# A change to a kernel

A Trainium2 kernel in raw Bass. Each change is traced through the code before it is run; then its result is given, and at the end why.

## The inputs

From the reference program:

~~~python
kernel_name = 'mk_flamingo_gated_d1_seqx_r4_1cbab5'
~~~

The reference program's inputs, by name, type and shape:

~~~text
x: float32 [2, 1024, 256]
ctx_1024: float32 [2, 64, 256]
g_xattn: float32 [1]
g_ffn: float32 [1]
L0_xattn_Wq: float32 [256, 1024]
L0_xattn_Wk: float32 [256, 1024]
L0_xattn_Wv: float32 [256, 1024]
L0_xattn_Wo: float32 [1024, 256]
L0_xattn_bo: float32 [256]
L0_ffn_gate_w: float32 [256, 8]
L0_ffn_w1: float32 [8, 256, 1024]
L0_ffn_b1: float32 [8, 1024]
L0_ffn_w2: float32 [8, 1024, 256]
L0_ffn_b2: float32 [8, 256]
~~~

## The kernel

This version passes the check below. Parts that the changes do not touch are left out, as marked.

~~~python
import concourse.bass as bass
from concourse import mybir
from contextlib import ExitStack
def gated_cross_attention_moe_kernel(nc, x, xT, ctx_tokens, g_xattn, g_ffn, Wq, Wk, Wv, Wo, bo,
                                     gate_w, w1, b1, w2, b2, out):
    f32 = mybir.dt.float32
    f32r = mybir.dt.float32r
    u32 = mybir.dt.uint32
    i32 = mybir.dt.int32
    ALU = mybir.AluOpType
    ACT = mybir.ActivationFunctionType
    AX = mybir.AxisListType.X
    ds = bass.ds
    P = 128
    B, M, D = ctx_tokens.shape
    S = out.shape[0] // B
# ... lines 17 to 22 left out
    TB = S // P
    KD = D // P
    NP = HD // P
    NF = F // P
    HM = H * M
    CH = 512
    NCH = S // CH
    BANK = 512
    NQ = B * TOP
# ... lines 32 to 35 left out
    def x_block(b, t0, t1):
        first = next(n for n, (part, u0, u1) in enumerate(_X_BLOCKS) if part == b and u0 <= t0 and t1 <= u1)
# ... lines 38 to 40 left out
    out_rows = out.rearrange("(b p t) d -> p b t d", b=B, t=TB)
    cursor = [(nc.sbuf_base + 63) // 64 * 64]
    def place(name, shape, dtype=f32, at=None):
        size = 4
        for n in shape[1:]:
            size *= n
        offset = cursor[0] if at is None else at[0]
        t = nc.alloc_sbuf_tensor_at(name, shape, dtype, offset=offset)
        (cursor if at is None else at)[0] = offset + (size + 31) // 32 * 32
        return t
# ... lines 51 to 59 left out
    ve_p = place("ve_p", [P, TB])
    nu_p = place("nu_p", [P, TB])
    ve_x = place("ve_x", [P, NT])
    ve_y = place("ve_y", [P, NT])
    dm = place("dm", [P, TB])
    nu = place("nu", [P, TB])
# ... lines 66 to 91 left out
    bo_rows = place("bo_rows", [M, D])
    warm_w = place("warm_w", [P, P])
    warm = place("warm", [1, 2])
    b2_rows = place("b2_rows", [E, D])
    mixT = place("mixT", [E, P])
    cursor[0] = (cursor[0] + 63) // 64 * 64
    first = [cursor[0]]
    wk_sb = place("wk_sb", [P, KD, HD], at=first)
    wv_sb = place("wv_sb", [P, KD, HD], at=first)
    wo_sb = place("wo_sb", [P, NP, D], at=first)
    wqT = place("wqT", [P, NP, D], at=first)
    kT_sb = place("kT_sb", [P, NP, B, M], at=first)
    vT_sb = place("vT_sb", [P, NP, B, M], at=first)
    ctx_sb = place("ctx_sb", [P, D], at=first)
    ctxT = place("ctxT", [P, KD, P], at=first)
    XT0, XT1 = 6, 14
    raw_home = [cursor[0]]
    xs = [place("xs0", [P, XT1 - XT0, KD, P], at=raw_home)]
    spread = [place("spread0", [P, 2, P, TB - XT0], at=raw_home)]
    assert raw_home[0] <= cursor[0] + 2 * KD * HD * 4
    spread_home = [cursor[0] + 3 * KD * HD * 4]
    spread.append(place("spread1", [P, 2, P, NT - TB], at=spread_home))
    assert spread_home[0] <= cursor[0] + 4 * KD * HD * 4
    first2 = [cursor[0]]
    stage_w1 = [place("stage_w1_0", [P, KD, F], at=first2)]
    stage_w2 = [place("stage_w2_0", [P, NF, D], at=first2)]
    w1_hi = place("w1_hi", [P, KD, F], f32r, at=first2)
    w1_lo = place("w1_lo", [P, KD, F], f32r, at=first2)
    w2_hi = [place("w2_hi_0", [P, NF, D], f32r, at=first2)]
    w2_lo = [place("w2_lo_0", [P, NF, D], f32r, at=first2)]
    w1_home = first2[0] - 4 * KD * F * 4
    first3 = [first2[0]]
    traw_home = [first2[0]]
    oT = place("oT", [P, KD, S], at=first2)
    yb = place("yb", [P, 2, D], at=first3)
    xs.append(place("xs1", [P, NT - XT1, KD, P], at=first3))
    assert first3[0] <= first2[0]
    HF = F // 2
# ... lines 130 to 136 stand in the diff
    a_hi = place("a_hi", [P, KD, B * HM], f32r, at=second)
    a_lo = place("a_lo", [P, KD, B * HM], f32r, at=second)
    vw = place("vw", [P, B * NP, 2 * D], f32r, at=second)
    sx_home = [second[0]]
    sx = place("sx", [P, 2, HM], at=second)
    third = [second[0]]
    pT_hi = place("pT_hi", [P, 2, NP, P], f32r, at=second)
    pT_lo = place("pT_lo", [P, 2, NP, P], f32r, at=second)
    xT_hi = place("xT_hi", [P, 2, KD, P], f32r, at=second)
    xT_lo = place("xT_lo", [P, 2, KD, P], f32r, at=second)
    xn = place("xn", [P, 2, D], at=second)
    yT_home = second[0]
    yT_hi = place("yT_hi", [P, KD, NT * P], f32r, at=second)
    yT_lo = place("yT_lo", [P, KD, NT * P], f32r, at=second)
    t_hi = place("t_hi", [P, 4, CH], f32r, at=second)
    t_lo = place("t_lo", [P, 4, CH], f32r, at=second)
    late_home = [second2[0]]
    stage_w1.append(place("stage_w1_1", [P, KD, F], at=second2))
    stage_w2.append(place("stage_w2_1", [P, NF, D], at=second2))
    wx_lo = [place("wx_lo_0", [P, NB, HF], f32r, at=late_home)]
    snap_late = place("snap_2", [P, CH], at=late_home)
    assert late_home[0] <= second2[0]
    wx_hi.append(place("wx_hi_1", [P, NB, HF], f32r, at=second2))
    snap.append(place("snap_1", [P, CH], at=second2))
    w2_hi.append(place("w2_hi_1", [P, NF, D], f32r, at=second2))
    w2_lo.append(place("w2_lo_1", [P, NF, D], f32r, at=second2))
    h_hi = place("h_hi", [P, 4, CH], f32r, at=second2)
    traw = [place("traw_0", [P, 4, CH], at=second2), place("traw_1", [P, 4, CH], at=traw_home)]
    assert second2[0] <= sx_home[0]
    gel = place("gel", [P, 4, CH], at=sx_home)
    assert sx_home[0] <= third[0]
    h_lo = place("h_lo", [P, 4, CH], f32r, at=third)
    wx_lo.append(place("wx_lo_1", [P, NB, HF], f32r, at=third))
    assert third[0] <= yT_home
    snap.append(snap_late)
    def as_f32(ap):
        return ap.bitcast(f32)
    stack = ExitStack()
    with stack:
        ps = stack.enter_context(nc.psum_tensor("ps", [P, 8, BANK], f32))
# ... lines 177 to 185 left out
        mixT_done, mixT_ready, b2_done, b2_added = (sem(n) for n in ("mixT_done", "mixT_ready", "b2_done", "b2_added"))
# ... lines 187 to 212 left out
        h_done, gelu_done, hhi_ready, hlo_ready, w2_done = (
            sem(n) for n in ("h_done", "gelu_done", "hhi_ready", "hlo_ready", "w2_done"))
        prod_done, snap_done, csum_done = (sem(n) for n in ("prod_done", "snap_done", "csum_done"))
        sum_ready, wx_hi_done, wx_lo_done = (sem(n) for n in ("sum_ready", "wx_hi_done", "wx_lo_done"))
        w2x_hi_done, w2x_lo_done, hhi_by_act = (sem(n) for n in ("w2x_hi_done", "w2x_lo_done", "hhi_by_act"))
        t_raw, t_hi_done, t_lo_done = (sem(n) for n in ("t_raw", "t_hi_done", "t_lo_done"))
        FREE_BANKS, FREE_GELS, FREE_SPLITS = 2, 4, 4
# ... lines 220 to 229 left out
        UNITS = NF // 2
        LAST = (NQ - 1) * UNITS - 1
        N0 = NCH * NF
        TURN, FINAL = UNITS, 2 * UNITS
        ALPHA, BETA, DELTA, SPARE = 4, 5, 6, 7
        A11, A12, A22, S1, S2, S3, S4 = range(NB)
        T1, T3, T2, T4 = range(4)
        C11, C22, C12, C21 = range(4)
        WX_ORDER = [A22, A11, A12, S1, S3, S2, S4]
# ... lines 239 to 247 left out
        def columns(b, col):
            return ds((b * NCH + chunk_of(b, col)) * CH, CH)
        def part_of(i):
            return {C11: (0, 0), C22: (1, 1), C12: (0, 1), C21: (1, 0)}[i]
# ... lines 252 to 254 left out
        def h_of(g, i):
            return N0 + 4 * g + i
        def products(g, k):
            return NB * g + k
# ... lines 259 to 262 left out
        def raw_block(w, blk):
            k, half = {A11: (0, 0), A12: (1, 0), A22: (1, 1), S1: (1, 1), S3: (0, 1), S2: (0, 0), S4: (1, 0)}[blk]
            return w[:, k, half * HF:(half + 1) * HF]
        T_END = NT - CH // P
        TILE_HOME = [(2, 0), (2, D), (3, 0), (SPARE, 0)]
        def tile_acc(j):
            bank, c0 = TILE_HOME[j]
            return ps[:, bank, c0:c0 + D]
        def back_bank(pair):
            return (DELTA, BETA, DELTA, BETA, BETA, DELTA)[pair]
        def sum_is_through(eng, b, c):
            if b == 0:
                eng.wait_ge(w2_done, FREE_SPLITS + h_of(TURN - 1, (C21, C12)[c]) + 1)
            else:
                eng.wait_ge(w2_done, FREE_SPLITS + h_of(LAST, 0) + 2)
                eng.wait_ge(oTT_done, TB // 2)
        oT0_ready, oT1_ready, oTT_done, x2_done, stored = (
            sem(n) for n in ("oT0_ready", "oT1_ready", "oTT_done", "x2_done", "stored"))
# ... lines 281 to 286 left out
        GRP_BANK = dict(zip(groups, [0, 1, 2, 3, 4, 5, 6, 0, 1, 2, 3, 4, 6, 4, 5, 0, 6] + [0, 1] * len(LATE)))
# ... lines 288 to 309 left out
        X_PARTS = [(0, TB // 2), (TB // 2, TB), (TB, NT)]
        X_BY_DVE = X_PARTS[1][0]
        SPREAD_PARTS = [(XT0, TB), (TB, NT)]
# ... lines 313 to 321 left out
        def wait_pos(eng, s, v):
            if v > 0:
                eng.wait_ge(s, v)
        block = stack.enter_context(nc.Block())
        @block.sync
        def _(sp):
            def load_x(i, b, t0, t1):
                sp.dma_start(xt[:, b * TB + t0:b * TB + t1, :], x_block(b, t0, t1)).then_inc(ld_x[i], 16)
# ... lines 330 to 332 left out
            load_x(1, 0, 2, TB // 2)
# ... lines 334 to 339 left out
            load_x(2, 0, TB // 2, TB)
            sp.dma_start(wo_sb[:, :, :], Wo.rearrange("(k p) n -> p k n", p=P)).then_inc(ld_wo, 16)
            sp.dma_start(bo_rows[:, :], bo.rearrange("(o n) -> o n", o=1).broadcast_to([M, D])).then_inc(ld_bo, 16)
            load_x(3, 1, 0, TB)
# ... lines 344 to 359 left out
            for q in range(NQ):
# ... lines 361 to 363 left out
                elif q == TOP:
# ... lines 365 to 378 left out
                if q == NQ - 1:
                    sp.wait_ge(w2x_lo_done, counted(q, 0, 2))
                sp.dma_start(stage_w2[stage][:, :, :],
                             w2[ds(e, 1), :, :].rearrange("o (k p) n -> p (o k) n", p=P)).then_inc(staged_w2[stage], 16)
            for i in range(T_END // 2):
                b, t = i * 2 // TB, i * 2 % TB
                sp.wait_ge(x2_done, i + 1)
                sp.dma_start(out_rows[:, b, t:t + 2, :], xt[:, i * 2:i * 2 + 2, :]).then_inc(stored, 16)
            sp.wait_ge(tile_ready, 1)
            sp.dma_start(out_rows[:, B - 1, T_END - TB:T_END - TB + 2, :], xt[:, T_END:T_END + 2, :]).then_inc(stored, 16)
            for t in range(T_END + 2, NT):
                sp.wait_ge(tile_ready, t - T_END)
                sp.dma_start(out_rows[:, B - 1, t - TB:t - TB + 1, :], xt[:, t:t + 1, :]).then_inc(stored, 16)
            sp.wait_ge(stored, 16 * (NT // 2 + 1))
        @block.gpsimd
        def _(pool):
# ... lines 395 to 462 left out
            for t in range(TB, NT):
# ... lines 464 to 468 left out
                pool.wait_ge(xc_ready, NT + t - TB)
# ... lines 470 to 472 left out
        def _(act):
# ... lines 474 to 476 left out
            def y_high(t, bank, c0, until):
                act.wait_ge(yT_done, until)
                for k in range(KD):
                    last = nc.scalar.activation(yT_hi[:, k, t * P:(t + 1) * P],
                                                ps[:, bank, c0 + k * P:c0 + (k + 1) * P],
                                                ACT.Copy, accum_out=ysum[:, k, t:t + 1])
# ... lines 483 to 486 left out
            def w1_high(half):
                cols = slice(half * F // 2, (half + 1) * F // 2)
                act.wait_ge(staged_half[half], 16)
                nc.scalar.activation(w1_hi[:, :, cols], stage_w1[0][:, :, cols], ACT.Copy).then_inc(w_hi_done, 1)
            def w2_high(half):
# ... lines 492 to 494 left out
                nc.scalar.activation(w2_hi[0][:, rows, :], stage_w2[0][:, rows, :], ACT.Copy,
# ... lines 496 to 500 left out
            def group(kind, i):
                n = number[(kind, i)]
                bank = ps[:, GRP_BANK[(kind, i)], :]
                if kind in ("kT", "vT"):
                    act.wait_ge(grp_done, n + 1)
                    dst = kT_sb if kind == "kT" else vT_sb
                    nc.scalar.activation(dst[:, 4 * i:4 * i + 4, :, :].rearrange("p m b j -> p (m b j)"), bank, ACT.Copy,
                                         scale=SCALE if kind == "kT" else 1.0).then_inc(grp_act, 1)
                if kind == "A":
                    act.wait_ge(grp_done, n + 1)
                    nc.scalar.activation(a_part(a_hi, i), bank.rearrange("p (m b x) -> p m b x", m=4, b=B),
                                         ACT.Copy).then_inc(grp_hi, 1)
                if kind == "VW":
# ... lines 514 to 518 left out
                    nc.scalar.activation(vw[:, 2 * i:2 * i + 2, 0:D], bank.rearrange("p (m n) -> p m n", m=2),
                                         ACT.Copy, scale=tg[:, 0:1]).then_inc(grp_hi, 1)
            def x_high(t):
# ... lines 522 to 526 left out
                src = ps[:, 7, 0:D].rearrange("p (k i) -> p k i", k=KD) if t < XT0 else x_raw(t)
                nc.scalar.activation(xT_hi[:, t % 2, :, :], src, ACT.Copy).then_inc(xhi_ready, 1)
# ... lines 529 to 551 left out
            def step(s, par):
                t = s - 2
                if active(t):
                    for half in range(2):
# ... lines 556 to 558 left out
                        nc.scalar.activation(pT_hi[:, par, 4 * half:4 * half + 4, :],
                                             ps[:, 4 + half, :].rearrange("p (m i) -> p m i", m=4),
                                             ACT.Copy).then_inc(phi_ready, 1)
# ... lines 562 to 592 left out
            def finish(b, c):
# ... lines 594 to 596 left out
                nc.scalar.activation(oT[:, 0, c * CH:(c + 1) * CH], ps[:, 2 * c, :], ACT.Identity,
                                     bias=b2sel[:, b, 0:1]).then_inc(oT0_ready, 1)
            act.sem_inc(gelu_done, FREE_BANKS)
            def y_high_1(t):
                y_high(t, 6 + t % 2, 0, t + 1)
            def high(n):
                act.wait_ge(gelu_done, n + 1 + FREE_BANKS)
                act.wait_ge(w2_done, n + 1)
                nc.scalar.activation(h_hi[:, n % 4, :], gel[:, n % 4, :], ACT.Copy).then_inc(hhi_by_act, 1)
            def block_high(q, i):
# ... lines 607 to 610 left out
                if q == NQ - 1:
                    act.wait_ge(prod_done, products(TURN, 0))
                nc.scalar.activation(wx_hi[slot][:, blk, :], raw_block(stage_w1[stage], blk),
                                     ACT.Copy).then_inc(wx_hi_done, 1)
            def rows_high(q, part):
                slot, stage, rows = q % TOP, stage_of(q), slice((1 - part) * UNITS, (2 - part) * UNITS)
                act.wait_ge(staged_w2[stage], 16 if q == 1 else 16 * q)
                act.wait_ge(w2_done, FREE_SPLITS + NCH * NF * (q - 1))
                nc.scalar.activation(w2_hi[slot][:, rows, :], stage_w2[stage][:, rows, :], ACT.Copy,
                                     scale=swt[:, q:q + 1]).then_inc(w2x_hi_done, 1)
            def differences_high(b, i):
                n = T_ORDER[i]
                act.wait_ge(t_raw, 8 * b + T_STEP[n])
                if b > 0:
                    act.wait_ge(prod_done, products(TURN - 1, {T2: 3, T1: 4, T3: 5, T4: 7}[n]))
                nc.scalar.activation(t_hi[:, n, :], traw[b][:, n, :], ACT.Copy).then_inc(t_hi_done, 1)
            def along_expert_0(n):
                if n in Y_AT:
                    y_high_1(Y_AT[n])
                if n == SHARES_AT:
                    route(1)
                if n == 8:
                    rows_high(1, 0)
                if n == 9:
                    block_high(1, RAW)
                if n == 10:
                    block_high(1, RAW + 1)
                if n == 11:
                    block_high(1, RAW + 2)
                    block_high(1, RAW + 3)
                if n in (12, 13):
                    differences_high(0, 2 * (n - 12))
                    differences_high(0, 2 * (n - 12) + 1)
                if n == 14:
                    rows_high(1, 1)
            for n in range(N0):
                act.wait_ge(h_done, n + 1)
                act.wait_ge(hlo_ready, n + 1)
                h_bank = EARLY_BANK[n] if n < 3 else 4 + n % 2
                nc.scalar.activation(gel[:, n % 4, :], ps[:, h_bank, :], ACT.Gelu,
                                     bias=b1sel[:, 0, 0, n % NF:n % NF + 1]).then_inc(gelu_done, 1)
                if n == 0:
                    w2_high(1)
                    act.wait_ge(out_done, NT)
                high(n)
                along_expert_0(n)
                if n == NF - 1:
                    for f in BETWEEN:
                        if f in Y_BETWEEN:
                            y_high_1(Y_BETWEEN[f])
                        if f - BETWEEN[0] < RAW:
                            block_high(1, f - BETWEEN[0])
            act.wait_ge(sel_ready, B)
# ... lines 664 to 678 stand in the diff
                                     scale=1.0 if i in (C11, C12) else -1.0).then_inc(gelu_done, 1)
            def unit(g):
                q, by_act = expert_of(g), g < FINAL
                snapshot(g, 0, ALPHA)
                if g == 0:
                    block_high(q + 1, 0)
                    block_high(q + 1, 1)
                if g == 1:
                    rows_high(q + 1, 0)
                if g == 2:
                    block_high(q + 1, RAW + 2)
                    block_high(q + 1, RAW + 3)
                if g == TURN + 1:
                    block_high(q + 1, 0)
                    block_high(q + 1, 1)
                if g == TURN + 2:
                    rows_high(q + 1, 0)
                if g == TURN + 3:
                    block_high(q + 1, RAW + 2)
                    block_high(q + 1, RAW + 3)
                gelu(g, C11)
                snapshot(g, 1, ALPHA)
                if by_act:
                    high(h_of(g, C11))
                snapshot(g, 2, DELTA)
                if g == 0:
                    block_high(q + 1, 2)
                if g == 1:
                    block_high(q + 1, RAW)
                    block_high(q + 1, RAW + 1)
                if g == 2:
                    rows_high(q + 1, 1)
                if g == TURN - 1:
                    differences_high(1, 0)
                    differences_high(1, 1)
                if g == TURN:
                    finish(0, 1)
                if g == TURN + 1:
# ... lines 717 to 722 left out
                gelu(g, C22)
                if by_act:
                    high(h_of(g, C22))
                gelu(g, C12)
# ... lines 727 to 731 left out
                if by_act:
                    high(h_of(g, C12))
                    high(h_of(g, C21))
                if g == TURN - 1:
                    differences_high(1, 3)
            for g in range(LAST + 1):
# ... lines 738 to 740 left out
        def _(dve):
# ... lines 742 to 746 left out
            def norm(t0, t1, mean, rstd, var, parts=range(4)):
# ... lines 748 to 761 left out
                for part in (1, 2, 3):
                    if part in parts:
# ... lines 764 to 779 left out
            def group(kind, i):
                n = number[(kind, i)]
                bank = ps[:, GRP_BANK[(kind, i)], :]
                if kind == "ctxT":
                    dve.wait_ge(grp_done, n + 1)
                    nc.vector.tensor_copy(ctxT[:, :, :], bank[:, 0:D].rearrange("p (k i) -> p k i", k=KD)).then_inc(grp_dve, 1)
                if kind == "vT":
                    dve.wait_ge(grp_done, n + 1)
                    nc.vector.tensor_copy(vT_sb[:, 4 * i:4 * i + 4, :, :].rearrange("p m b j -> p (m b j)"),
                                          bank).then_inc(grp_dve, 1)
                if kind == "A":
                    dve.wait_ge(grp_hi, HI_AT[(kind, i)])
                    nc.vector.tensor_tensor(a_part(a_lo, i), bank.rearrange("p (m b x) -> p m b x", m=4, b=B),
                                            as_f32(a_part(a_hi, i)), ALU.subtract).then_inc(grp_dve, 1)
                if kind == "VW":
                    dve.wait_ge(tg_ready, 1)
                    dve.wait_ge(grp_hi, HI_AT[(kind, i)])
                    nc.vector.scalar_tensor_tensor(vw[:, 2 * i:2 * i + 2, D:2 * D],
                                                   bank.rearrange("p (m n) -> p m n", m=2), tg[:, 0:1],
# ... lines 799 to 805 left out
            def x_low(t):
                q = t % 2
                src = ps[:, 7, 0:D].rearrange("p (k i) -> p k i", k=KD)
                dve.wait_ge(xhi_ready, t + 1)
                nc.vector.tensor_tensor(xT_lo[:, q, :, :], src, as_f32(xT_hi[:, q, :, :]),
# ... lines 811 to 815 left out
            x_stats(1, range(2, TB // 2))
# ... lines 817 to 826 left out
            x_stats(2, range(TB // 2, TB))
            def step(s, par):
# ... lines 829 to 866 left out
                if active(t) and t >= 2:
                    q = (par + 1) % 2
                    dve.wait_ge(xhi_ready, t + 1)
                    src = ps[:, 7, 0:D].rearrange("p (k i) -> p k i", k=KD) if t < XT0 else x_raw(t)
                    nc.vector.tensor_tensor(xT_lo[:, q, :, :], src, as_f32(xT_hi[:, q, :, :]),
# ... lines 872 to 900 left out
                if s in (2, 3):
                    x_stats(3, range(TB + 4 * (s - 2), TB + 4 * (s - 2) + 4))
# ... lines 903 to 940 left out
            def y_low(t, bank, c0, until):
                dve.wait_ge(yhi_ready, until)
                nc.vector.tensor_tensor(yT_lo[:, :, t * P:(t + 1) * P],
                                        ps[:, bank, c0:c0 + D].rearrange("p (k i) -> p k i", k=KD),
                                        as_f32(yT_hi[:, :, t * P:(t + 1) * P]), ALU.subtract).then_inc(ylo_ready, 1)
            def route_means(b):
                link(nc.vector.tensor_reduce(rep[:, :], ysum[:, :, b * TB:(b + 1) * TB], AX, ALU.add))
# ... lines 948 to 998 left out
            def block_sum(q, i):
                blk = WX_ORDER[RAW + i]
                nxt = stage_w1[stage_of(q)]
                other, spent = {S1: (S3, A22), S3: (S2, None), S2: (S1, A11), S4: (S2, A12)}[blk]
                if spent is not None:
                    dve.wait_ge(wx_lo_done, counted(q, WX_ORDER.index(spent) + 1, NB))
# ... lines 1005 to 1008 left out
            def block_low(q, i):
                blk, slot = WX_ORDER[i], q % TOP
                dve.wait_ge(wx_hi_done, counted(q, i + 1, NB))
                if q == TOP and i == 0:
                    dve.wait_ge(wx_lo_done, NB)
                    dve.wait_ge(w2x_lo_done, 2)
                nc.vector.tensor_tensor(wx_lo[slot][:, blk, :], raw_block(stage_w1[stage_of(q)], blk),
                                        as_f32(wx_hi[slot][:, blk, :]), ALU.subtract).then_inc(wx_lo_done, 1)
            def rows_low(q, part):
                slot, rows = q % TOP, slice((1 - part) * UNITS, (2 - part) * UNITS)
                dve.wait_ge(w2x_hi_done, counted(q, part + 1, 2))
                nc.vector.scalar_tensor_tensor(w2_lo[slot][:, rows, :], stage_w2[stage_of(q)][:, rows, :],
                                               swt[:, q:q + 1], as_f32(w2_hi[slot][:, rows, :]), ALU.mult,
                                               ALU.subtract).then_inc(w2x_lo_done, 1)
# ... lines 1023 to 1026 left out
            def differences(b, i):
                t1, t2, t3, t4 = (traw[b][:, n, :] for n in (T1, T2, T3, T4))
                if i == 0:
                    dve.wait_ge(ylo_ready, (b + 1) * TB)
# ... lines 1031 to 1057 left out
            def split(n):
                dve.wait_ge(gelu_done, n + 1 + FREE_BANKS)
                dve.wait_ge(w2_done, n + 1)
                nc.vector.tensor_copy(h_hi[:, n % 4, :], gel[:, n % 4, :]).then_inc(hhi_ready, 1)
                dve.wait_ge(hhi_ready, n + 1 - h_of(FINAL, 0))
                nc.vector.tensor_tensor(h_lo[:, n % 4, :], gel[:, n % 4, :], as_f32(h_hi[:, n % 4, :]),
                                        ALU.subtract).then_inc(hlo_ready, 1)
            def remainder(g, i):
                if g < FINAL:
                    low(h_of(g, i))
                else:
                    split(h_of(g, i))
# ... lines 1070 to 1106 left out
                if n == 14:
                    block_low(1, RAW + 3)
                    differences_low(0, 1)
                    differences_low(0, 2)
                if n == 15:
                    rows_low(1, 0)
                    rows_low(1, 1)
            def second_residual(pair):
                tiles = xt[:, 2 * pair:2 * pair + 2, :]
                dve.wait_ge(oTT_done, pair + 1)
                nc.vector.tensor_tensor(tiles, ps[:, back_bank(pair), :].rearrange("p (t d) -> p t d", t=2), tiles,
                                        ALU.add).then_inc(x2_done, 1)
            def b2_mix():
                dve.wait_ge(mixT_done, 1)
                nc.vector.tensor_copy(mixT[:, :], ps[0:E, DELTA, 0:P]).then_inc(mixT_ready, 1)
            def b2_row():
                dve.wait_ge(b2_done, 1)
                tiles = xt[:, T_END:NT, :]
                row = ps[:, BETA, 0:D].unsqueeze(1).broadcast_to([P, NT - T_END, D])
                nc.vector.tensor_tensor(tiles, row, tiles, ALU.add).then_inc(b2_added, 1)
            def finish(b, c):
                sum_is_through(dve, b, c)
                if b == 0 and c == NCH - 1:
                    dve.wait_ge(t_lo_done, 4 * B)
                nc.vector.tensor_scalar(oT[:, 1, c * CH:(c + 1) * CH], ps[:, 2 * c + 1, :], b2sel[:, b, 1:2],
                                        None, ALU.add).then_inc(oT1_ready, 1)
            for n in range(N0):
                low(n)
                along_expert_0(n)
                if n == NF - 1:
                    for f in BETWEEN:
                        if f in Y_BETWEEN:
                            y_low_1(Y_BETWEEN[f])
                        if f - BETWEEN[0] < RAW:
                            block_low(1, f - BETWEEN[0])
                        if f == BETWEEN[1]:
                            differences(0, 4)
                        if f == BETWEEN[3]:
# ... lines 1145 to 1151 stand in the diff
                                        ALU.add).then_inc(csum_done, 1)
            def unit(g):
                q = expert_of(g)
                if g > 0:
                    remainder(g - 1, C21)
                if g == TURN:
# ... lines 1158 to 1164 stand in the diff
                    differences(1, 0)
                if g == 1:
                    block_sum(q + 1, 0)
                    block_sum(q + 1, 1)
                    block_low(q + 1, 2)
                if g == 2:
                    block_low(q + 1, RAW)
                    block_low(q + 1, RAW + 1)
                    differences(1, 5)
                if g == TURN - 1:
                    block_low(q + 1, RAW + 3)
                    rows_low(q + 1, 0)
                if g == TURN:
                    differences_low(1, 3)
                    rows_low(q, 1)
                if g == TURN + 1:
                    block_low(q + 1, 0)
                    block_low(q + 1, 1)
                if g == TURN + 2:
                    block_sum(q + 1, 1)
                    block_sum(q + 1, 2)
                if g == TURN + 3:
                    block_low(q + 1, RAW)
                    block_low(q + 1, RAW + 1)
                    rows_low(q + 1, 0)
                if g == FINAL:
                    b2_mix()
                    rows_low(q, 1)
                if g in (FINAL + 1, FINAL + 2):
                    second_residual(2 * (g - FINAL - 1))
                remainder(g, C11)
                if g == 1:
                    differences(1, 3)
                if g == TURN - 1:
# ... lines 1199 to 1210 stand in the diff
                    differences(1, 1)
                    differences(1, 2)
                if g == 1:
                    block_sum(q + 1, 2)
                    block_sum(q + 1, 3)
                    differences(1, 4)
                if g == 2:
                    block_low(q + 1, RAW + 2)
                    differences(1, 6)
                    differences(1, 7)
                if g == TURN - 1:
                    differences_low(1, 1)
                if g == TURN:
                    finish(0, 0)
                if g == TURN + 1:
                    block_low(q + 1, 2)
                    block_sum(q + 1, 0)
                if g == TURN + 2:
                    block_sum(q + 1, 3)
                if g == TURN + 3:
                    block_low(q + 1, RAW + 2)
                remainder(g, C12)
            for g in range(LAST + 1):
                unit(g)
            remainder(LAST, C21)
            finish(B - 1, 0)
            for pair in (TB // 2, TB // 2 + 1):
                second_residual(pair)
            dve.wait_ge(b2_added, 1)
            dve.wait_ge(tile_done, 1)
            pair = xt[:, T_END:T_END + 2, :]
            nc.vector.tensor_tensor(pair, ps[:, TILE_HOME[0][0], :].rearrange("p (t d) -> p t d", t=2), pair,
                                    ALU.add).then_inc(tile_ready, 1)
            for t in range(T_END + 2, NT):
                dve.wait_ge(tile_done, t - T_END)
                nc.vector.tensor_tensor(xt[:, t, :], tile_acc(t - T_END), xt[:, t, :], ALU.add).then_inc(tile_ready, 1)
        @block.tensor
        def _(pe):
# ... lines 1249 to 1257 left out
            def group(kind, i):
                bank = ps[:, GRP_BANK[(kind, i)], :]
                if GRP_BEFORE[(kind, i)]:
                    wait_group_read(pe, *GRP_BEFORE[(kind, i)])
                if kind == "ctxT":
                    pe.wait_ge(ident_ready, 1)
                    pe.wait_ge(ld_ctx, 16)
                    for k in range(KD):
                        last = nc.tensor.transpose(bank[:, k * P:(k + 1) * P], ctx_sb[:, k * P:(k + 1) * P], ident[:, :])
                if kind in ("kT", "vT"):
# ... lines 1268 to 1270 left out
                    for m in range(4):
                        for k in range(KD):
                            c0 = (4 * i + m) * P
                            last = mm(bank[:, m * P:(m + 1) * P], w_sb[:, k, c0:c0 + P], ctxT[:, k, :],
# ... lines 1275 to 1319 left out
            def step(s, par):
# ... lines 1321 to 1364 left out
                if active(t):
# ... lines 1366 to 1377 left out
                    boff = (t // TB) * HM
# ... lines 1379 to 1396 left out
                if active(t):
                    if t % TB == 0:
                        wait_group_read(pe, "VW", 4 * (t // TB) + 3)
                    wait_pos(pe, x1_done, t - 1)
                    bm = (t // TB) * NP
# ... lines 1402 to 1405 left out
                        if m == 3 and s in Y_AFTER:
                            pe.wait_ge(ylo_ready, Y_AFTER[s])
                            y_transpose(Y_AFTER[s], 7, D)
                        vh, vl = (vw[:, ds(bm + m, 1), c * D:(c + 1) * D].rearrange("p o n -> p (o n)") for c in range(2))
                        last = three(acc, pT_hi[:, par, m, :], pT_lo[:, par, m, :], vh, vl, m == 0, m == NP - 1)
                    last.then_inc(out_done, 1)
            def y_transpose(t, bank, c0):
                pe.wait_ge(y_ready, t + 1)
                for k in range(KD):
                    last = nc.tensor.transpose(ps[:, bank, c0 + k * P:c0 + (k + 1) * P],
                                               yb[:, t % 2, k * P:(k + 1) * P], ident[:, :])
                last.then_inc(yT_done, 1)
            def route(b):
                pe.wait_ge(rep_ready, b + 1)
                pe.wait_ge(ylo_ready, (b + 1) * TB)
                pe.wait_ge(ld_gate, 16)
                for k in range(KD):
                    last = mm(ps[:, LOGITS[b], D:D + E], repb[:, k, :], gate_sb[:, k, :], start=(k == 0), stop=(k == KD - 1))
                last.then_inc(logits_done, 1)
            def first_layer(c, f):
                n, tok = c * NF + f, c * CH
                h_bank = EARLY_BANK[f] if n < 3 else 4 + f % 2
                if n >= OWN_BANK:
                    pe.wait_ge(gelu_done, n + 1)
                for k in range(KD):
                    hi, lo = (w[:, k, f * P:(f + 1) * P] for w in (w1_hi, w1_lo))
                    last = three(ps[:, h_bank, :], hi, lo, yT_hi[:, k, ds(tok, CH)], yT_lo[:, k, ds(tok, CH)],
                                 k == 0, k == KD - 1)
                last.then_inc(h_done, 1)
            run_steps(step)
            pe.wait_ge(plo_ready, 2 * NT)
            pe.sem_inc(w2_done, FREE_SPLITS)
            def token_tile(g, i, j):
                q, f, n = expert_of(g), piece_of(g, i)[0], h_of(g, i)
                first, last = q == TOP and f == 0, (g, i) == (LAST, C21)
                slot, toks, acc = q % TOP, slice(j * P, (j + 1) * P), tile_acc(j)
                hi, lo = h_hi[:, n % 4, toks], h_lo[:, n % 4, toks]
                mm(acc, hi, w2_hi[slot][:, f, :], start=first and j != 1, stop=False, skip_group_check=True)
# ... lines 1444 to 1455 stand in the diff
                    pe.wait_ge(hlo_ready, n + 1 + FREE_GELS)
                hi, lo = (w[:, f, d * P:(d + 1) * P] for w in (w_hi, w_lo))
                last = three(ps[:, c * KD + d, :], hi, lo, h_hi[:, n % 4, :], h_lo[:, n % 4, :], start, stop)
                if d == KD - 1:
                    last.then_inc(w2_done, 1)
            def second_layer(c, f):
                for d in range(KD):
                    second_layer_half(c, f, c * NF + f, d, w2_hi[0], w2_lo[0], f == 0, False)
            def behind_unit(g, part):
                if g == 0:
                    f, c = NF - BEHIND + part // KD, NCH - 1
                    second_layer_half(c, f, c * NF + f, part % KD, w2_hi[0], w2_lo[0], False, False)
                    return
                half_of(g - 1, part // KD, part % KD)
            def half_of(g, i, d):
                (f, c), q, n = piece_of(g, i), expert_of(g), h_of(g, i)
                slot = q % TOP
                if g % UNITS == 0 and i == C11 and d == 0:
                    pe.wait_ge(w2x_lo_done, counted(q, 2, 2))
                if g == TURN and i in (C11, C22) and d == 0:
                    pe.wait_ge(oT0_ready, (C11, C22).index(i) + 1)
                    pe.wait_ge(oT1_ready, (C11, C22).index(i) + 1)
                if q < TOP:
                    second_layer_half(c, f, n, d, w2_hi[slot], w2_lo[slot], False, (g, i) == (TURN - 1, (C21, C12)[c]))
                    return
                if c == 0:
                    second_layer_half(c, f, n, d, w2_hi[slot], w2_lo[slot], q == TOP and f == UNITS, (g, i) == (LAST, C12))
                    return
                if d == 0:
                    pe.wait_ge(hlo_ready, n + 1 + FREE_GELS)
                for j in (2 * d, 2 * d + 1):
                    last = token_tile(g, i, j)
                if d == KD - 1:
                    last.then_inc(w2_done, 1)
            def back(pair):
# ... lines 1491 to 1498 stand in the diff
                                               oT[:, j % KD, t0:t0 + P], ident[:, :])
                last.then_inc(oTT_done, 1)
            def y_transpose_1(t):
                if t == TB:
                    pe.wait_ge(x1_done, NT)
                if t == TB + 1:
                    pe.wait_ge(gelu_done, FREE_BANKS + 3)
                pe.wait_ge(ylo_ready, max(TB, t - 1))
                y_transpose(t, 6 + t % 2, 0)
            for c in range(NCH):
                for f in range(NF):
                    if c == 0:
                        if f < 3:
                            continue
                        if f == NF // 2:
                            pe.wait_ge(w_lo_done, 2)
                    first_layer(c, f)
                    if c * NF + f in Y_AT:
                        y_transpose_1(Y_AT[c * NF + f])
                    if c == 0 and f == BEHIND:
                        pe.wait_ge(w_lo_done, 3)
                    if f >= BEHIND:
                        second_layer(c, f - BEHIND)
                    if c * NF + f == PICK_AT:
                        route(1)
                if c == 0:
                    for f in BETWEEN:
                        if f == NF // 2:
                            pe.wait_ge(w_lo_done, PIECES0)
                        second_layer(c, f)
                        y_transpose_1(Y_BETWEEN[f])
            def weights(g, blk):
                if g % UNITS == 0:
                    pe.wait_ge(wx_lo_done, counted(expert_of(g), WX_ORDER.index(blk) + 1, NB))
                slot, cols = expert_of(g) % TOP, slice(g % UNITS * P, (g % UNITS + 1) * P)
                return wx_hi[slot][:, blk, cols], wx_lo[slot][:, blk, cols]
            def tokens(g, k, col):
                cols = columns(batch_of(g), col)
                return yT_hi[:, k, cols], yT_lo[:, k, cols]
            def differences(g, n):
                if g in (0, TURN):
                    pe.wait_ge(t_lo_done, 4 * batch_of(g) + T_ORDER.index(n) + 1)
                return t_hi[:, n, :], t_lo[:, n, :]
            def product(bank, w, y, start, stop):
                acc = ps[:, bank, :]
                mm(acc, w[0], y[0], start=start, stop=False, skip_group_check=True)
                mm(acc, w[0], y[1], start=False, stop=False, skip_group_check=True)
                mm(acc, w[1], y[0], start=False, stop=stop, skip_group_check=True).then_inc(prod_done, 1)
            def product_1(g):
                pe.wait_ge(gelu_done, FREE_BANKS + h_of(g, 0) - (g == 0))
                if g == TURN:
# ... lines 1550 to 1569 stand in the diff
                    pe.wait_ge(x2_done, 2 * (g - FINAL - 1) + 1)
                product(DELTA, weights(g, S1), differences(g, T1), True, False)
            def product_7(g):
                pe.wait_ge(snap_done, 3 * g + 2)
                product(ALPHA, weights(g, S3), differences(g, T3), False, False)
            def product_3(g):
# ... lines 1576 to 1590 stand in the diff
                behind_unit(g, 5)
                product_7(g)
                behind_unit(g, 6)
                product_3(g)
                behind_unit(g, 7)
                product_4(g)
            def unit(g):
                backs = g - FINAL - 1 if g in (FINAL + 1, FINAL + 2) else None
                behind_unit(g, 0)
                if g in (0, 1, TURN + 1):
                    behind_unit(g, 1)
                product_1(g)
                if g not in (0, 1, TURN + 1):
                    behind_unit(g, 1)
                if backs is not None:
# ... lines 1606 to 1613 stand in the diff
                behind_unit(g, 4)
                if backs is not None:
                    back(2 * backs + 1)
                if g == FINAL:
                    b2_row()
                product_7(g)
                behind_unit(g, 5)
                product_3(g)
                behind_unit(g, 6)
                product_4(g)
                behind_unit(g, 7)
            def last_tiles(g):
                for i in (C22, C12):
                    for d in range(KD):
                        half_of(g, i, d)
                for d in range(KD):
                    half_of(g, C11, d)
                for pair in (TB // 2, TB // 2 + 1):
                    back(pair)
                pe.wait_ge(hlo_ready, h_of(g, C21) + 1 + FREE_GELS)
                for j in range(CH // P):
                    last = token_tile(g, C21, j)
                    if j > 0:
                        last.then_inc(tile_done, 1)
            for g in range(LAST + 1):
                if g == TURN:
                    unit_at_turn(g)
                else:
                    unit(g)
            last_tiles(LAST)
_INS = ["x", "ctx_1024", "g_xattn", "g_ffn", "L0_xattn_Wq", "L0_xattn_Wk", "L0_xattn_Wv", "L0_xattn_Wo",
        "L0_xattn_bo", "L0_ffn_gate_w", "L0_ffn_w1", "L0_ffn_b1", "L0_ffn_w2", "L0_ffn_b2"]
_X_BLOCKS = [(0, 0, 2), (0, 2, 4), (0, 4, 8), (1, 0, 8)]
def _laid_out(a, name):
    import numpy as _np
    if name == "xT":
        b, s, d = a.shape
        a = a.reshape(b, 128, s // 128, d // 128, 128).transpose(4, 0, 2, 3, 1)
        a = a.reshape(128, b * s // 128, d // 128, 128)
# ... lines 1653 to 1682 left out
~~~

## The check

Each version is built for the chip and then run in the instruction-level simulator with its race detector on. The run must end, and the outputs must be finite and agree with the reference within bounds. A version can fail by a data race, a semaphore race, a deadlock, NaN or inf, wrong values, a read of memory that it has not written, or a refusal by the build. The simulator fills memory that was never written with NaN and refuses most reads of bytes that still belong to an earlier tile.

## Change 1, to the kernel above

~~~diff
--- before.py
+++ after.py
@@ -130,7 +130,7 @@
     NB = 7
     wx_home = [w1_home]
     wx_hi = [place("wx_hi_0", [P, NB, HF], f32r, at=wx_home)]
-    snap = [place("snap_0", [P, CH], at=wx_home)]
+    snap = [None]
     assert wx_home[0] <= w1_home + 2 * KD * F * 4
     second = [max(first[0], first2[0])]
     second2 = [second[0]]
@@ -664,15 +664,23 @@
             act.wait_ge(mix_ready, B)
             def snapshot(g, k, bank):
                 act.wait_ge(prod_done, products(g, (1, 3, 4)[k]))
-                nc.scalar.activation(snap[k][:, :], ps[:, bank, :], ACT.Copy).then_inc(snap_done, 1)
+                if k == 0 and g == FINAL + 1:
+                    act.wait_ge(b2_added, 1)
+                if k == 0 and g in (FINAL + 2, FINAL + 3):
+                    act.wait_ge(x2_done, 2 * (g - FINAL - 1))
+                dst = ps[:, BETA, :] if k == 0 else snap[k][:, :]
+                nc.scalar.activation(dst, ps[:, bank, :], ACT.Copy).then_inc(snap_done, 1)
             def gelu(g, i):
                 n, f = h_of(g, i), piece_of(g, i)[0]
                 if i == C21:
                     act.wait_ge(prod_done, products(g, NB))
                     src = ps[:, ALPHA, :]
+                elif i == C11:
+                    act.wait_ge(prod_done, products(g, 2))
+                    src = ps[:, BETA, :]
                 else:
-                    act.wait_ge(csum_done, 3 * g + (C11, C22, C12).index(i) + 1)
-                    src = snap[{C11: 0, C22: 2, C12: 1}[i]][:, :]
+                    act.wait_ge(csum_done, 2 * g + (C22, C12).index(i) + 1)
+                    src = snap[{C22: 2, C12: 1}[i]][:, :]
                 act.wait_ge(hlo_ready, n + 1)
                 nc.scalar.activation(gel[:, n % 4, :], src, ACT.Gelu,
                                      bias=b1sel[:, batch_of(g), expert_of(g) % TOP, f:f + 1],
@@ -1145,7 +1153,7 @@
                             differences(0, 5)
                             block_sum(1, 0)
             def block_total(g, k):
-                bank, part, product = ((BETA, 0, 2), (ALPHA, 2, 5), (DELTA, 1, 6))[k]
+                bank, part, product = ((ALPHA, 2, 5), (DELTA, 1, 6))[k]
                 dve.wait_ge(prod_done, products(g, product))
                 dve.wait_ge(snap_done, 3 * g + part + 1)
                 nc.vector.tensor_tensor(snap[part][:, :], ps[:, bank, :], snap[part][:, :],
@@ -1158,7 +1166,6 @@
                     differences_low(1, 2)
                 if g == FINAL:
                     block_low(q, RAW + 3)
-                block_total(g, 0)
                 if g == 0:
                     differences_low(0, 3)
                     block_low(q + 1, 0)
@@ -1199,12 +1206,12 @@
                     differences_low(1, 0)
                 if g == TURN:
                     finish(0, 1)
-                block_total(g, 1)
+                block_total(g, 0)
                 if g in (FINAL + 1, FINAL + 2):
                     second_residual(2 * (g - FINAL - 1) + 1)
                 if g == FINAL:
                     b2_row()
-                block_total(g, 2)
+                block_total(g, 1)
                 remainder(g, C22)
                 if g == 0:
                     block_low(q + 1, 1)
@@ -1444,12 +1451,12 @@
                 mm(acc, hi, w2_lo[slot][:, f, :], start=False, stop=False, skip_group_check=True)
                 return mm(acc, lo, w2_hi[slot][:, f, :], start=False, stop=last, skip_group_check=True)
             def b2_mix():
-                pe.wait_ge(csum_done, 3 * FINAL)
+                pe.wait_ge(csum_done, 2 * FINAL)
                 nc.tensor.transpose(ps[0:E, DELTA, 0:P], mix[:, TOP, :], ident[:, :]).then_inc(mixT_done, 1)
             def b2_row():
                 pe.wait_ge(ld_b2, 16)
                 pe.wait_ge(mixT_ready, 1)
-                pe.wait_ge(csum_done, 3 * FINAL + 1)
+                pe.wait_ge(gelu_done, FREE_BANKS + h_of(FINAL, C11) + 1)
                 mm(ps[:, BETA, 0:D], mixT[:, :], b2_rows[:, :], start=True, stop=True).then_inc(b2_done, 1)
             def second_layer_half(c, f, n, d, w_hi, w_lo, start, stop):
                 if d == 0:
@@ -1491,8 +1498,11 @@
                 ready = NCH if pair < TB // 2 else NCH + 1
                 pe.wait_ge(oT0_ready, ready)
                 pe.wait_ge(oT1_ready, ready)
-                pe.wait_ge(csum_done, (3 * (FINAL + 1), 3 * (FINAL + 1) + 1, 3 * (FINAL + 2), 3 * (FINAL + 2) + 1,
-                                       3 * LAST + 1, 3 * LAST + 3)[pair])
+                unit_of = FINAL + 1 + pair // 2
+                if back_bank(pair) == BETA:
+                    pe.wait_ge(gelu_done, FREE_BANKS + h_of(unit_of, C11) + 1)
+                else:
+                    pe.wait_ge(csum_done, 2 * (unit_of + (pair >= TB // 2)))
                 for j in range(2 * KD):
                     t0 = (2 * pair + j // KD) * P % S
                     last = nc.tensor.transpose(ps[:, back_bank(pair), j * P:(j + 1) * P],
@@ -1550,20 +1560,13 @@
                     pe.wait_ge(ylo_ready, NT)
                 product(ALPHA, weights(g, A11), tokens(g, 0, 0), True, False)
             def product_2(g):
-                if g == 0:
-                    pe.wait_ge(gelu_done, FREE_BANKS + N0)
-                else:
-                    pe.wait_ge(csum_done, 3 * (g - 1) + 1)
-                if g == FINAL + 1:
-                    pe.wait_ge(b2_added, 1)
-                if g in (FINAL + 2, FINAL + 3):
-                    pe.wait_ge(x2_done, 2 * (g - FINAL - 1))
-                product(BETA, weights(g, A12), tokens(g, 1, 0), True, True)
+                pe.wait_ge(snap_done, 3 * g + 1)
+                product(BETA, weights(g, A12), tokens(g, 1, 0), False, True)
             def product_6(g):
                 pe.wait_ge(snap_done, 3 * g + 1)
                 product(ALPHA, weights(g, S2), differences(g, T2), False, False)
             def product_5(g):
-                wait_pos(pe, csum_done, 3 * g)
+                wait_pos(pe, csum_done, 2 * g)
                 if g == FINAL:
                     pe.wait_ge(mixT_ready, 1)
                 if g in (FINAL + 1, FINAL + 2):
@@ -1576,15 +1579,15 @@
                 pe.wait_ge(snap_done, 3 * g + 3)
                 product(DELTA, weights(g, S4), tokens(g, 1, 1), False, True)
             def product_4(g):
-                pe.wait_ge(csum_done, 3 * g + 2)
+                pe.wait_ge(csum_done, 2 * g + 1)
                 product(ALPHA, weights(g, A22), differences(g, T4), False, True)
             def unit_at_turn(g):
                 behind_unit(g, 0)
                 behind_unit(g, 1)
                 product_1(g)
                 behind_unit(g, 2)
+                behind_unit(g, 3)
                 product_2(g)
-                behind_unit(g, 3)
                 product_6(g)
                 behind_unit(g, 4)
                 product_5(g)
@@ -1606,8 +1609,8 @@
                     back(2 * backs)
                 if g == FINAL:
                     b2_mix()
+                behind_unit(g, 2)
                 product_2(g)
-                behind_unit(g, 2)
                 product_6(g)
                 behind_unit(g, 3)
                 product_5(g)
~~~

### Trace

1. The hunks, in order.
- `snap_0` is dropped and `snap[0]` becomes `None`.
- ScalarE `snapshot`: for k = 0 it copies ALPHA (bank 4) into BETA (bank 5), with new waits on `b2_added` and `x2_done`. `gelu(C11)` reads BETA on `prod_done`. The `csum_done` counts become 2 per unit.
- `block_total` loses the BETA entry. One call is removed and two are renumbered.
- PE `b2_mix` waits `csum_done` 2·FINAL. PE `b2_row` waits `gelu_done`.
- `back`: waits `gelu_done` for BETA pairs and `csum_done` for DELTA pairs.
- `product_2`: waits `snap_done` 3g+1 and runs with start False. `product_5` and `product_4` get rescaled waits.
- `unit_at_turn` and `unit`: one `behind_unit` moves ahead of `product_2`.

2. Constants. `range(NB)` has 7 blocks. `along_expert_0` runs to n = 15 and the accumulators `c * KD + d` fill banks 0 to 3, which fits NCH = 2, KD = 2, NF = 8, N0 = 16, UNITS = 4, TURN = 4, FINAL = 8. With NQ = 4, LAST = 11 = FINAL+3. This agrees with the old tuple in `back` (`3 * LAST + 1` for pair 4).

3. New operand. ScalarE copies fp32 from PSUM bank 4 to PSUM bank 5. The Trainium skill, "PSUM — Partial Sum Buffer", lets ScalarE read PSUM and write 4-byte dtypes there. `snap[0]` is no longer indexed: `snapshot` picks BETA for k = 0, `gelu` uses 2 and 1, and `block_total` uses parts 2 and 1. The operand is legal.

4. Does `product_2` add onto the seed? Its first matmul now has `start=False`, and it lands on bytes that ScalarE wrote. The same page states that ScalarE writes leave the written-bits alone. A matmul without `first_mm` adds where the bit is set and overwrites where it is clear. A 4-byte transpose sets the bits, and `first_mm` clears the whole bank on the quadrants written. So the state of bank 5 before each `product_2` decides the result.

5. Bits of BETA, unit by unit.
- g = 0: the last PE writer of bank 5 is `first_layer` with `h_bank = 4 + f % 2`, f = 7. It writes all 512 columns on 128 partitions, so all bits are set and the product adds to the seed.
- g = 1 to 8: no matmul with start touches bank 5 between these products. `TILE_HOME` uses banks 2, 3 and 7, and `b2_mix` writes DELTA. The bits stay set and C11 = product 1 + product 2.
- Inside unit 8, after `product_5` and `behind_unit(g, 4)`, `b2_row` runs `mm(ps[:, BETA, 0:D], mixT[:, :], b2_rows[:, :], start=True, stop=True)`. `mixT` is [E, P], so the output has 128 partitions and touches all four quadrants. The start clears the bits of all 512 columns and sets only 0:D. D = KD·128 = 256, which agrees with `TILE_HOME` placing `(2, D)` as the second half of a bank.
- g = 9: PE order is `behind_unit(9,0)`, `behind_unit(9,1)` and `product_1` in either order, `back(0)`, `behind_unit(9,2)`, `product_2`. `back_bank(0)` is DELTA, so bank 5 gets no PE write in between. ScalarE writes the seed over all 512 columns. The first matmul of `product_2` adds on columns 0 to 255 and overwrites columns 256 to 511.

In unit 9, C11 therefore loses the A11 product for half the tokens of the chunk. The Gelu input is finite but lacks one of the two K halves of the contraction.

6. Later units. `back(1)` in unit 9 writes four fp32 transposes into BETA, at j·128 for j = 0 to 3. If each clears the bank as `first_mm` does, only columns 384 to 511 stay set, and unit 10 loses the seed on 384 columns, as unit 11 does after `back(3)` in unit 10. The flag on `nc.tensor.transpose` is not printed, so this adds to step 5 at most and is not needed for it.

7. Is the ScalarE write of BETA ordered after earlier users?
- g = 0: the previous reader is the ScalarE Gelu at n = 15 on bank 5. `high(15)` waits `gelu_done` ≥ 16 + FREE_BANKS on the same engine, and `product_1(0)` precedes the snapshot. That closes it.
- g ≥ 1: the previous reader is `gelu(g-1, C11)`. `product_1(g)` waits `gelu_done` ≥ FREE_BANKS + h_of(g,0), which covers all Gelus of unit g−1, and the snapshot waits for that product.
- g = 9: `b2_added` covers the VectorE read of the b2 row.
- g = 10: `x2_done` ≥ 2 covers pair 1. g = 11: `x2_done` ≥ 4 covers pair 3. Both pairs are BETA pairs.
These are the waits removed from `product_2`, now held by ScalarE and passed on through `snap_done`.

8. ALPHA and BETA at once. `product_2` and `product_6` both wait `snap_done` 3g+1, so the ScalarE read of ALPHA and write of BETA are complete. `gelu(C11)` waits `prod_done` 7g+2 and reads bank 5 while PE writes bank 4, a different bank.

9. PE writes into BETA after the Gelu. The C11 Gelu is the first of its unit, so its count is 2 + h_of(g,C11) + 1.
- `b2_row` waits this count for g = 8.
- `back`: pair 1 gives unit_of 9, pair 3 gives 10, and pair 4 gives 11 = LAST. Each is the unit whose Gelu last read BETA.
- Pair 4 against the VectorE read of pair 3: `snapshot(11,0)` waited `x2_done` 4 and precedes that Gelu. Ordered.

10. `csum_done` counts. ALPHA total gives 2g+1 and DELTA total gives 2g+2.
- `gelu(C22)` waits 2g+1 for snap[2], and `gelu(C12)` waits 2g+2 for snap[1].
- `product_4` waits 2g+1, and `product_5` waits 2g.
- `b2_mix` waits 16, the DELTA total of unit 7.
- `back`: pair 0 waits 18, pair 2 waits 20, pair 5 waits 2·(11+1) = 24, the final count.
All of them match the old meaning at the new rate. The two increments come from one engine, with distinct waits in front.

11. Can the moved instructions deadlock? `behind_unit(g, 2)` is `half_of(g-1, 1, 0)`, which waits `hlo_ready` for C22 of unit g−1. VectorE produced that in unit g−1, without needing product 2 of unit g. At TURN, parts 2 and 3 are C22 of unit 3, with the same dependence. `gelu(g, C11)` waits `hlo_ready` n+1, which is unchanged. `snapshot(9,0)` waits `b2_added`, which follows PE `b2_row` of unit 8, and `snapshot(10,0)` waits pair 1 of unit 9. `b2_row` waits on the C11 Gelu of unit 8, which needs `product_2(8)`, issued earlier, and its unchanged `hlo_ready` count. No cycle forms.

12. The removed `block_total(g, 0)` carried waits on `prod_done` 7g+2 and `snap_done` 3g+1 for VectorE. The printed VectorE work that follows has its own waits. The bodies of `low` and `differences_low` are left out.

13. Weighing. The orderings and counts close and no cycle appears. The fault in step 5 happens on every schedule: `b2_row` clears the bits of BETA columns 256 to 511, and `product_2(9)` then overwrites the seed. The simulator follows the written-bits, so the run should end with finite outputs that miss the reference for the affected batch 1 tokens. The forecast is wrong values.

Verdict before the run: it gives wrong values (chance of passing: 7 in 100).

### Result

The version failed with a data race.

~~~text
RaceCondition: Single-core race (core 0)
WRITE(snap_2_131) without proper synchronization with prior op READ(stage_w2_1_129) which is DVE instruction #361, but this WRITE is only synchronized with DVE instructions through #358.
Prior Instruction I-2286 : DVE TensorScalarPtr wait:S[w2x_hi_done]>=1 out=[dt.float32r@w2_lo_1_135_set+1024:[[2048, 128], [1, 1024]]] in=[dt.float32@stage_w2_1_129_set+1024:[[2048, 128], [1, 1024]], dt.float32@swt_88_set+1:[[4, 128], [1, 1]], dt.float32@w2_hi_1_134_set+1024:[[2048, 128], [1, 1024]]] op0=AluOpType.mult reverse0=False op1=AluOpType.subtract reverse1=False apply_transpose=False is_tensor_scalar_addr=False is_scalar_tensor_tensor=True is_tensor_tensor_scan=False negate_second_output=False  update:S[w2x_lo_done]++1
Current Instruction I-1156 : ACT Activation wait:S[prod_done]>=4 out=[dt.float32@snap_2_131_set:[[512, 128], [1, 512]]] in=[dt.float32@ps_set+3072:[[4096, 128], [1, 512]], 0, 1, 0] func=ActivationFunctionType.Copy  update:S[snap_done]++1
~~~

## Trying a fix

ACT's `snapshot(0, 2, DELTA)`, which waits `prod_done` 4, writes `snap_2`. With the sizes of trace step 2, it starts 14336 bytes into `late_home`, on rows 6 and 7 of `stage_w2_1`. DVE #361, `rows_low(1, 0)` at n = 15, reads rows 4 to 7. Formerly `gelu(0, C11)` waited for `csum_done` 1, issued after both `rows_low(1, ...)` calls; the change's `prod_done` wait dropped that order. ACT needs `w2x_lo_done` before this snapshot; 2 covers both calls. Step 5 names a second fault: `b2_row` clears BETA's bits, and `back(1)` and `back(3)` likely do too. Units 9 to 11 need all 512 columns marked again after the DVE reads and before the seed. A full-width matmul in front of `product_1` does this, and that product's `prod_done` orders the ACT write.

~~~diff
--- before.py
+++ after.py
@@ -665,4 +665,6 @@
             def snapshot(g, k, bank):
                 act.wait_ge(prod_done, products(g, (1, 3, 4)[k]))
+                if k == 2 and g == 0:
+                    act.wait_ge(w2x_lo_done, 2)
                 if k == 0 and g == FINAL + 1:
                     act.wait_ge(b2_added, 1)
@@ -1559,4 +1561,9 @@
                 if g == TURN:
                     pe.wait_ge(ylo_ready, NT)
+                if g > FINAL:
+                    pe.wait_ge(b2_added, 1)
+                    wait_pos(pe, x2_done, 2 * (g - FINAL - 1))
+                    mm(ps[:, BETA, :], weights(g, A11)[0], tokens(g, 0, 0)[0], start=True, stop=True,
+                       skip_group_check=True)
                 product(ALPHA, weights(g, A11), tokens(g, 0, 0), True, False)
             def product_2(g):
~~~

`w2x_lo_done` 2 orders both stage reads before `snap_2` is written, and their inputs come from ACT work already issued. The added matmul sets every BETA bit; ScalarE then replaces its data with the seed, and `product_2` adds. Its waits rest on unit g−1 only, so no cycle is expected. Risks are another order that the dropped `csum_done` wait supplied, likely around the left-out lines of ACT `finish`, and accumulation onto an engine-written seed. The odds favour a pass. Chance of passing: 77 in 100.

The patched version passed the check.

The run confirms the patched version as a whole; it was not run on a chip. The `w2x_lo_done` wait cures the race, though count 1 would do: `rows_low(1, 1)` reads rows 0 to 3, outside `snap_2`. The runs do not prove the added matmul's need. It costs three matmuls, with PE waits before `product_1`. The forecast's "rest on unit g−1 only" is false: in units 10 and 11, `b2_added` comes from unit 8. The remark on ACT `finish` guesses at left-out lines.

## Why change 1 failed

A write needs a semaphore chain from the last read of its bytes on another engine, under whatever name that read used. The Trainium skill, "Trainium Architecture — The Big Picture", states that engines synchronise only through semaphores, so a chip could compute `w2_lo_1` from overwritten bytes (not run). Before the change, VectorE's in-order `block_total(0, 0)` and the `csum_done` wait of `gelu(0, C11)` supplied this chain.

The cleared bits of step 5 are a second fault by the printed `start=True` and the rule of step 4; no run showed it.

The trace in hindsight. Step 12 listed only the waits inside the removed block: "carried waits on `prod_done` 7g+2 and `snap_done` 3g+1 for VectorE". It never asked what its `csum_done` increment told ScalarE. Step 10 rescaled the surviving counts without noting that `gelu(g, C11)` had lost its `csum_done` wait.

No step visited `snap_late = place("snap_2", [P, CH], at=late_home)`. Adding the sizes from `late_home`, and reading `rows_low(1, 0)` against `snapshot(g, 2, DELTA)`, would have shown the unordered pair.

Step 13's "The orderings and counts close" is false. Its forecast of wrong values on every schedule is not borne out by any run: the first stopped at the race, and the patched version adds a matmul that sets the bits. Step 11's "`behind_unit(g, 2)` is `half_of(g-1, 1, 0)`" is false at g = 0, where `behind_unit` calls `second_layer_half` for expert 0. Its remainder comes from VectorE's loop over `N0`, so no cycle forms there either. The semaphore counts in steps 7, 9 and 10 recount correctly.

To carry over. When a change removes a cross-engine wait or moves it to another semaphore, list every later access on the waiting engine, and on the engines that wait for it in turn, and check that a chain still orders it after each conflicting access on another engine and, off TensorE, on the same engine. Check buffers placed over earlier ones with `at=` under the old names too, including on the first loop trip.
